# Pacing of the indirect scatter DMAs that place token rows into expert slots

A Trainium2 kernel in raw Bass, reviewed for correctness before it was run.

## The reference

~~~python
import numpy as np
import jax
import jax.numpy as jnp
def _softmax(x, axis=-1):
    return jax.nn.softmax(x, axis=axis)
def _gelu(x):
    return jax.nn.gelu(x, approximate=True)
def _silu(x):
    return jax.nn.silu(x)
def _sigmoid(x):
    return jax.nn.sigmoid(x)
def _layernorm(x, axis=-1, eps=1e-05):
    m = jnp.mean(x, axis=axis, keepdims=True)
    v = jnp.var(x, axis=axis, keepdims=True)
    return (x - m) / jnp.sqrt(v + eps)
def _scatter_add(tgt, idx, src, axis=0):
    return tgt.at[idx].add(src)
def _segment_sum(src, seg, n):
    return jax.ops.segment_sum(src, seg, n)
kernel_name = 'mk_adaln_attn_ffn_d1_seqx_r4_74dc9a'
def setup_inputs(seed: int=0):
    np.random.seed(seed)
    _w = jnp.asarray
    def _rec_inputs():
        import jax
        import jax.numpy as jnp
        _rk = jax.random.key(seed)
        x = -0.0003929 + 0.9999 * jax.random.normal(jax.random.fold_in(_rk, 1), (64, 64, 256), jnp.float32)
        _lenS = 64 - jax.random.randint(jax.random.fold_in(_rk, 7), (64,), 0, max(1, 64 // 4) + 1, jnp.int32)
        _lenS2 = 64 - jax.random.randint(jax.random.fold_in(_rk, 8), (64,), 0, max(1, 64 // 4) + 1, jnp.int32)
        itok_B_0_15 = jax.random.randint(jax.random.fold_in(_rk, 11), (64,), 0, 16, jnp.int32)
        itok_B_0_3 = jax.random.randint(jax.random.fold_in(_rk, 12), (64,), 0, 4, jnp.int32)
        return (x, itok_B_0_15, itok_B_0_3)
    x, itok_B_0_15, itok_B_0_3 = _rec_inputs()
    def _L0_cond_setup():
        import jax, jax.numpy as jnp
        import numpy as np
        INPUT_DIM = 256
        OUTPUT_DIM = 256
        NUM_CATEGORIES = 16
        B, S = (32, 128)
        key = jax.random.key(seed)
        kx, kw, kb, ki = jax.random.split(key, 4)
        k = 1.0 / np.sqrt(INPUT_DIM)
        x = jax.random.normal(kx, (B, S, INPUT_DIM), dtype=jnp.float32)
        weight = jax.random.uniform(kw, (NUM_CATEGORIES, INPUT_DIM, OUTPUT_DIM), dtype=jnp.float32, minval=-k, maxval=k)
        bias = jax.random.uniform(kb, (NUM_CATEGORIES, OUTPUT_DIM), dtype=jnp.float32, minval=-k, maxval=k)
        emb_ids = jax.random.randint(ki, (B,), 0, NUM_CATEGORIES, dtype=jnp.int64)
        return {'x': x, 'emb_ids': emb_ids, 'weight': weight, 'bias': bias}
    _L0_cond_all = _L0_cond_setup()
    _L0_cond_in = {k: v for k, v in _L0_cond_all.items() if k in ('weight', 'bias')}
    del _L0_cond_all
    def _L0_attn_setup():
        import jax, jax.numpy as jnp
        import numpy as np
        EMBED_DIM = 256
        NUM_HEADS = 16
        HEAD_DIM = EMBED_DIM // NUM_HEADS
        LORA_R = 8
        ALPHA = 1.0
        B, S = (2, 512)
        def lora_linear(x, W, b, A, Bm):
            return x @ W.T + b + x @ A.T @ Bm.T * (ALPHA / LORA_R)
        key = jax.random.key(seed)
        ks = jax.random.split(key, 20)
        d = {'x': jax.random.normal(ks[0], (B, S, EMBED_DIM), dtype=jnp.float32)}
        names = ['q', 'k', 'v', 'o']
        i = 1
        for n in names:
            d['W' + n] = jax.random.normal(ks[i], (EMBED_DIM, EMBED_DIM), jnp.float32) * 0.02
            i += 1
            d['b' + n] = jnp.zeros((EMBED_DIM,), jnp.float32)
            d['A' + n] = jax.random.normal(ks[i], (LORA_R, EMBED_DIM), jnp.float32) * 0.02
            i += 1
            d['B' + n] = jax.random.normal(ks[i], (EMBED_DIM, LORA_R), jnp.float32) * 0.02
            i += 1
        d['rezero'] = jnp.zeros((1,), jnp.float32) + 0.1
        return d
    _L0_attn_all = _L0_attn_setup()
    _L0_attn_in = {k: v for k, v in _L0_attn_all.items() if k in ('Wq', 'bq', 'Aq', 'Bq', 'Wk', 'bk', 'Ak', 'Bk', 'Wv', 'bv', 'Av', 'Bv', 'Wo', 'bo', 'Ao', 'Bo', 'rezero')}
    del _L0_attn_all
    def _L0_cond2_setup():
        import jax, jax.numpy as jnp
        import numpy as np
        D = 256
        RANK = 16
        ALPHA = 16.0
        SCALING = ALPHA / RANK
        N_LANG = 4
        B, S = (32, 512)
        key = jax.random.key(seed)
        k1, k2, k3, k4, k5 = jax.random.split(key, 5)
        x = jax.random.normal(k1, (B, S, D), dtype=jnp.float32)
        language_ids = jax.random.randint(k2, (B,), 0, N_LANG, dtype=jnp.int32)
        lora_A = jax.random.normal(k3, (N_LANG, RANK, D), dtype=jnp.float32) * 0.02
        lora_B = jax.random.normal(k4, (N_LANG, D, RANK), dtype=jnp.float32) * 0.02
        lang_embed = jax.random.normal(k5, (N_LANG, D), dtype=jnp.float32) * 0.02
        return {'x': x, 'language_ids': language_ids, 'lora_A': lora_A, 'lora_B': lora_B, 'lang_embed': lang_embed}
    _L0_cond2_all = _L0_cond2_setup()
    _L0_cond2_in = {k: v for k, v in _L0_cond2_all.items() if k in ('lora_A', 'lora_B', 'lang_embed')}
    del _L0_cond2_all
    def _L0_ffn_setup():
        import jax, jax.numpy as jnp
        import numpy as np
        D = 256
        E = 12
        HS = 2 * D
        HR = 3 * D
        TAU = 1.5
        def _geglu(h):
            a, g = jnp.split(h, 2, axis=-1)
            return a * jax.nn.gelu(g, approximate=False)
        key = jax.random.key(seed)
        ks = jax.random.split(key, 12)
        def xavier(k, shape):
            fan_in, fan_out = (shape[-2], shape[-1])
            lim = jnp.sqrt(6.0 / (fan_in + fan_out))
            return jax.random.uniform(k, shape, jnp.float32, -lim, lim)
        x = jax.random.normal(ks[0], (2, 256, D), jnp.float32)
        Ws1 = xavier(ks[1], (D, 2 * HS))
        bs1 = jnp.zeros((2 * HS,), jnp.float32)
        Ws2 = xavier(ks[2], (HS, D))
        bs2 = jnp.zeros((D,), jnp.float32)
        We1 = xavier(ks[3], (E, D, 2 * HR))
        be1 = jnp.zeros((E, 2 * HR), jnp.float32)
        We2 = xavier(ks[4], (E, HR, D))
        be2 = jnp.zeros((E, D), jnp.float32)
        Wr = xavier(ks[5], (D, E))
        br = jnp.zeros((E,), jnp.float32)
        return {'x': x, 'Ws1': Ws1, 'bs1': bs1, 'Ws2': Ws2, 'bs2': bs2, 'We1': We1, 'be1': be1, 'We2': We2, 'be2': be2, 'Wr': Wr, 'br': br}
    _L0_ffn_all = _L0_ffn_setup()
    _L0_ffn_in = {k: v for k, v in _L0_ffn_all.items() if k in ('Ws1', 'bs1', 'Ws2', 'bs2', 'We1', 'be1', 'We2', 'be2', 'Wr', 'br')}
    del _L0_ffn_all
    return {'x': x, 'itok_B_0_15': itok_B_0_15, 'itok_B_0_3': itok_B_0_3, 'L0_cond_weight': _L0_cond_in['weight'], 'L0_cond_bias': _L0_cond_in['bias'], 'L0_attn_Wq': _L0_attn_in['Wq'], 'L0_attn_bq': _L0_attn_in['bq'], 'L0_attn_Aq': _L0_attn_in['Aq'], 'L0_attn_Bq': _L0_attn_in['Bq'], 'L0_attn_Wk': _L0_attn_in['Wk'], 'L0_attn_bk': _L0_attn_in['bk'], 'L0_attn_Ak': _L0_attn_in['Ak'], 'L0_attn_Bk': _L0_attn_in['Bk'], 'L0_attn_Wv': _L0_attn_in['Wv'], 'L0_attn_bv': _L0_attn_in['bv'], 'L0_attn_Av': _L0_attn_in['Av'], 'L0_attn_Bv': _L0_attn_in['Bv'], 'L0_attn_Wo': _L0_attn_in['Wo'], 'L0_attn_bo': _L0_attn_in['bo'], 'L0_attn_Ao': _L0_attn_in['Ao'], 'L0_attn_Bo': _L0_attn_in['Bo'], 'L0_attn_rezero': _L0_attn_in['rezero'], 'L0_cond2_lora_A': _L0_cond2_in['lora_A'], 'L0_cond2_lora_B': _L0_cond2_in['lora_B'], 'L0_cond2_lang_embed': _L0_cond2_in['lang_embed'], 'L0_ffn_Ws1': _L0_ffn_in['Ws1'], 'L0_ffn_bs1': _L0_ffn_in['bs1'], 'L0_ffn_Ws2': _L0_ffn_in['Ws2'], 'L0_ffn_bs2': _L0_ffn_in['bs2'], 'L0_ffn_We1': _L0_ffn_in['We1'], 'L0_ffn_be1': _L0_ffn_in['be1'], 'L0_ffn_We2': _L0_ffn_in['We2'], 'L0_ffn_be2': _L0_ffn_in['be2'], 'L0_ffn_Wr': _L0_ffn_in['Wr'], 'L0_ffn_br': _L0_ffn_in['br']}
def reference(x, itok_B_0_15, itok_B_0_3, L0_cond_weight, L0_cond_bias, L0_attn_Wq, L0_attn_bq, L0_attn_Aq, L0_attn_Bq, L0_attn_Wk, L0_attn_bk, L0_attn_Ak, L0_attn_Bk, L0_attn_Wv, L0_attn_bv, L0_attn_Av, L0_attn_Bv, L0_attn_Wo, L0_attn_bo, L0_attn_Ao, L0_attn_Bo, L0_attn_rezero, L0_cond2_lora_A, L0_cond2_lora_B, L0_cond2_lang_embed, L0_ffn_Ws1, L0_ffn_bs1, L0_ffn_Ws2, L0_ffn_bs2, L0_ffn_We1, L0_ffn_be1, L0_ffn_We2, L0_ffn_be2, L0_ffn_Wr, L0_ffn_br):
    import jax
    import jax.numpy as jnp
    def _L0_cond_ref(x, emb_ids, weight, bias):
        import jax, jax.numpy as jnp
        import numpy as np
        INPUT_DIM = 256
        OUTPUT_DIM = 256
        NUM_CATEGORIES = 16
        B, S = (32, 128)
        ids = emb_ids.reshape(-1).astype(jnp.int32)
        w = weight[ids]
        b = bias[ids]
        return jnp.einsum('bsi,bij->bsj', x, w) + b[:, None, :]
    def _L0_attn_ref(x, Wq, bq, Aq, Bq, Wk, bk, Ak, Bk, Wv, bv, Av, Bv, Wo, bo, Ao, Bo, rezero):
        import jax, jax.numpy as jnp
        import numpy as np
        EMBED_DIM = 256
        NUM_HEADS = 16
        HEAD_DIM = EMBED_DIM // NUM_HEADS
        LORA_R = 8
        ALPHA = 1.0
        B, S = (2, 512)
        def lora_linear(x, W, b, A, Bm):
            return x @ W.T + b + x @ A.T @ Bm.T * (ALPHA / LORA_R)
        bsz, seq_len, _ = x.shape
        Q = lora_linear(x, Wq, bq, Aq, Bq).reshape(bsz, seq_len, NUM_HEADS, HEAD_DIM)
        K = lora_linear(x, Wk, bk, Ak, Bk).reshape(bsz, seq_len, NUM_HEADS, HEAD_DIM)
        V = lora_linear(x, Wv, bv, Av, Bv).reshape(bsz, seq_len, NUM_HEADS, HEAD_DIM)
        scores = jnp.einsum('bqhd,bkhd->bhqk', Q, K) / np.sqrt(HEAD_DIM).astype(np.float32)
        slopes = 0.5 ** jnp.arange(NUM_HEADS, dtype=jnp.float32)
        pos = jnp.arange(seq_len, dtype=jnp.float32)
        rel = pos[None, :] - pos[:, None]
        scores = scores + slopes[None, :, None, None] * rel[None, None, :, :]
        attn = jax.nn.softmax(scores, axis=-1)
        out = jnp.einsum('bhqk,bkhd->bqhd', attn, V).reshape(bsz, seq_len, EMBED_DIM)
        out = lora_linear(out, Wo, bo, Ao, Bo)
        return x + rezero * out
    def _L0_cond2_ref(x, language_ids, lora_A, lora_B, lang_embed):
        import jax, jax.numpy as jnp
        import numpy as np
        D = 256
        RANK = 16
        ALPHA = 16.0
        SCALING = ALPHA / RANK
        N_LANG = 4
        B, S = (32, 512)
        A = lora_A[language_ids]
        Bm = lora_B[language_ids]
        emb = lang_embed[language_ids]
        t = jnp.einsum('bsd,brd->bsr', x, A)
        lora_out = jnp.einsum('bsr,bdr->bsd', t, Bm) * SCALING
        return lora_out + emb[:, None, :]
    def _L0_ffn_ref(x, Ws1, bs1, Ws2, bs2, We1, be1, We2, be2, Wr, br):
        import jax, jax.numpy as jnp
        import numpy as np
        D = 256
        E = 12
        HS = 2 * D
        HR = 3 * D
        TAU = 1.5
        def _geglu(h):
            a, g = jnp.split(h, 2, axis=-1)
            return a * jax.nn.gelu(g, approximate=False)
        B, T, Dm = x.shape
        xf = x.reshape(-1, Dm)
        ys = _geglu(xf @ Ws1 + bs1) @ Ws2 + bs2
        logits = (xf @ Wr + br) / TAU
        top_val, top_idx = jax.lax.top_k(logits, 2)
        top_w = jax.nn.softmax(top_val, axis=-1)
        onehot = jax.nn.one_hot(top_idx, E, dtype=x.dtype)
        w = jnp.einsum('nke,nk->ne', onehot, top_w)
        h = jnp.einsum('nd,edh->enh', xf, We1) + be1[:, None, :]
        act = _geglu(h)
        yE = jnp.einsum('enh,ehd->end', act, We2) + be2[:, None, :]
        yr = jnp.einsum('end,ne->nd', yE, w)
        return (ys + yr).reshape(B, T, Dm)
    x = x + _L0_attn_ref(_L0_cond_ref(x, itok_B_0_15, L0_cond_weight, L0_cond_bias), L0_attn_Wq, L0_attn_bq, L0_attn_Aq, L0_attn_Bq, L0_attn_Wk, L0_attn_bk, L0_attn_Ak, L0_attn_Bk, L0_attn_Wv, L0_attn_bv, L0_attn_Av, L0_attn_Bv, L0_attn_Wo, L0_attn_bo, L0_attn_Ao, L0_attn_Bo, L0_attn_rezero)
    x = x + _L0_ffn_ref(_L0_cond2_ref(x, itok_B_0_3, L0_cond2_lora_A, L0_cond2_lora_B, L0_cond2_lang_embed), L0_ffn_Ws1, L0_ffn_bs1, L0_ffn_Ws2, L0_ffn_bs2, L0_ffn_We1, L0_ffn_be1, L0_ffn_We2, L0_ffn_be2, L0_ffn_Wr, L0_ffn_br)
    return x
_drawn_inputs = setup_inputs
def setup_inputs(seed=0):
    import zlib
    import numpy as np
    out = dict(_drawn_inputs(seed))
    spreads = {'L0_attn_bq': (0.0, 0.8),
     'L0_attn_bk': (0.0, 2.0),
     'L0_attn_bv': (0.0, 0.8),
     'L0_attn_bo': (0.0, 0.8),
     'L0_ffn_bs1': (0.0, 0.8),
     'L0_ffn_bs2': (0.0, 0.38),
     'L0_ffn_be1': (0.0, 0.8),
     'L0_ffn_be2': (0.0, 0.534),
     'L0_ffn_br': (0.0, 0.1)}
    factors = {'L0_attn_Wq': 8.0,
     'L0_attn_Aq': 8.0,
     'L0_attn_Bq': 8.0,
     'L0_attn_Wk': 8.0,
     'L0_attn_Ak': 8.0,
     'L0_attn_Bk': 8.0,
     'L0_attn_Wv': 8.0,
     'L0_attn_Av': 8.0,
     'L0_attn_Bv': 8.0,
     'L0_attn_Wo': 8.0,
     'L0_attn_Ao': 8.0,
     'L0_attn_Bo': 8.0,
     'L0_ffn_Ws1': 8.0,
     'L0_ffn_Ws2': 8.0,
     'L0_ffn_We1': 8.0,
     'L0_ffn_We2': 8.0}
    for name, (base, spread) in spreads.items():
        noise = np.random.default_rng([zlib.crc32(name.encode()), seed]).standard_normal(out[name].shape)
        drawn = base * np.exp(spread * noise) if base else spread * noise
        out[name] = jnp.asarray(drawn.astype(out[name].dtype))
    for name, factor in factors.items():
        out[name] = (out[name] * factor).astype(out[name].dtype)
    return out
~~~

## The kernel before

This version passed the check below.

Parts that the change does not touch are left out, as marked.

~~~python
import numpy as np
import concourse.bass as bass
from concourse import mybir
from contextlib import ExitStack
P = 128
B, S, D = 64, 64, 256
H, HD = 16, 16
NCAT, NLANG, RANK, LR = 16, 4, 16, 8
NE, HR, HS = 12, 768, 512
TAU = 1.5
TOK = B * S
NT = TOK // P
KC = D // P
U = 2 * P
NLR = NLANG * RANK
TW = NLR + NLANG + 1
TWP = 72
W_COL, ID_COL = TW, TW + 1
BW = TWP - NLR
RN = RANK + NE
NS = (2 * TOK + NE * (P - 1)) // P
NJ, NJS = HR // 2 // P, HS // 2 // P
CW = 2 * P
UNITS = NE * NJ + NJS
HH = NJ * P
E2 = HR // P * D
SCRATCH = 14240
RING = 6
YR = 3
NEG = -3.0e38
CONST_COLS = dict(ident=P, tri=P, kmask=2, kv=2, count_down=NE, tile_start=NT, slot_tile=NS,
                  block=NLANG * NE, past_high=1, past_mid=1, lang_row=1, one_row=1)
SMALL_COLS = dict(wr_raw=KC * NE, bq=KC, bk=KC, rz=1, wr=NE)
ALI = P + 4 * S
def adaln_attn_moe(nc, args, out):
    f32, bf16, i32, u32 = mybir.dt.float32, mybir.dt.bfloat16, mybir.dt.int32, mybir.dt.uint32
    ALU, ACT, AX = mybir.AluOpType, mybir.ActivationFunctionType, mybir.AxisListType
# ... lines 38 to 41 left out
    with ctx:
        def sb(name, shape, dt=f32):
            return ctx.enter_context(nc.sbuf_tensor(name, shape, dt))
        def sem(name):
            return ctx.enter_context(nc.semaphore(name))
        x2_dram = nc.dram_tensor("x2_dram", [TOK, D], f32).ap()
        slot_rows = nc.dram_tensor("slot_rows", [NS * P, TWP], f32).ap()
# ... lines 49 to 169 left out
        ps = ctx.enter_context(nc.psum_tensor("ps", [P, 8, 512], f32))
# ... lines 171 to 188 left out
        d_stage = [sem(f"d_stage{j}") for j in range(NJ)]
        d_w2, d_be2, d_scatter, gate_col = sem("d_w2"), sem("d_be2"), sem("d_scatter"), sem("gate_col")
        merge_ps, merge_sb, r_gap, r_exp, r_chosen, r_rank, r_slots, r_gates, r_done = [sem(n) for n in (
            "merge_ps", "merge_sb", "r_gap", "r_exp", "r_chosen", "r_rank", "r_slots", "r_gates", "r_done")]
# ... lines 193 to 195 left out
        (rowT_ps, rowT_sb, h_ps, g_ok, act_ok, gb_ok, y_ps, y_ok) = [sem(n) for n in (
            "rowT_ps", "rowT_sb", "h_ps", "g_ok", "act_ok", "gb_ok", "y_ps", "y_ok")]
        d_out_low, d_out_high, d_dummy = [sem(n) for n in ("d_out_low", "d_out_high", "d_dummy")]
        sh_ps, shg_ok, sha_ok, shy_ps, comb_ok = [sem(n) for n in ("sh_ps", "shg_ok", "sha_ok", "shy_ps", "comb_ok")]
        first_loads = [
            (consts[:, :], a["consts"]), (small, a["small"]), (ali_f, a["alibi"]),
            (aT.rearrange("p c l n -> p (c l n)"), a["lora_aT"]), (a_rows, a["lora_a"]), (ba[:, :, :].rearrange("p c n -> p (c n)"), a["lora_ba"]),
            (lang_i[:, :], a["lang_of"]), (lang_b[:, :], a["lang_rows"]), (bv_half, a["bv_half"]), (bo_bc, a["bo_rows"])]
        ALL_FIRST = 16 * len(first_loads)
        PROJECTIONS = (1, 2, 0, 3)
        def turn(i, odd):
            return 8 * i + (8 if odd else 16)
        overlap = [e for e in range(NE) if (e + 1) * E2 > SCRATCH]
        low_tiles = -(-(NE * E2 - SCRATCH) // D)
        def copy_first(engine, copy, t, s, j):
            e = engine.value_load(expert_of[0:1, ds(t, 1)], min_val=0, max_val=NE - 1)
            copy(w1x[s % 2][:, j * CW:(j + 1) * CW], w1m[:, ds(e * (NJ * CW) + j * CW, CW)]).then_inc(w1x_ok[j], 1)
        n_merge = UNITS
        block = ctx.enter_context(nc.Block())
        @block.sync
        def _(sp):
            sp.dma_start(cat_i[:, :], a["itok_B_0_15"].unsqueeze(0)).then_inc(d_cat, 16)
            def load_first(j, src):
                sp.dma_start(stage_w[j].rearrange("p c r n -> p (c r n)"), src).then_inc(d_stage[j], 16)
            def first_of(e, j):
                return a["we1"][ds(e, 1), j, :, :].rearrange("o p n -> (o p) n")
            def load_x(i, s):
                sp.dma_start(x_in[s], a["x_both"][ds(i, 1), :, :].rearrange("o p n -> (o p) n")).then_inc(d_x[s], 16)
            def load_condition(i, s):
                for b in range(2):
                    cat = sp.value_load(cat_i[0:1, ds(i * 2 + b, 1)], min_val=0, max_val=NCAT - 1)
                    sp.dma_start(cond_w[s][:, b].rearrange("p c n -> p (c n)"), a["cond_w"][ds(cat, 1), :, :].rearrange(
                        "o p n -> (o p) n")).then_inc(d_cw[s], 16)
                    sp.dma_start(cond_bias[s][b * S:(b + 1) * S, :], a["L0_cond_bias"][ds(cat, 1), :].rearrange(
                        "o n -> (o n)").partition_broadcast(S)).then_inc(d_cb[s], 16)
            def load_tile(i, odd):
                if not (isinstance(i, int) and i < 2):
                    sp.wait_ge(xbo_sb, i - 1)
                    sp.wait_ge(c_ok, i - 1)
                load_x(i, int(odd))
                load_condition(i, int(odd))
            def load_be1(g):
                sp.dma_start(l_be1, a["be1_rows"][ds(g, 1), :, :].rearrange("o p n -> (o p) n")).then_inc(d_be1, 16)
            load_x(0, 0)
            for n in PROJECTIONS[0:2]:
                sp.dma_start(wm[n].rearrange("p c n -> p (c n)"), a["wT"][n]).then_inc(d_wT[n], 16)
            sp.wait_ge(d_cat, 16)
            load_condition(0, 0)
            for n in PROJECTIONS[2:]:
                sp.dma_start(wm[n].rearrange("p c n -> p (c n)"), a["wT"][n]).then_inc(d_wT[n], 16)
            sp.dma_start(bs2_bc[:, :], a["bs2_rows"]).then_inc(d_bs2, 16)
            load_tile(1, True)
            for j in range(NJS):
                load_first(j, a["ws1"][j])
            load_be1(0)
            load_tile(2, False)
            load_first(2, first_of(0, 2))
            load_tile(3, True)
            sp.dma_start(ws2[:, :, :].rearrange("p k n -> p (k n)"), a["ws2"]).then_inc(d_ws2, 16)
            for i in range(1, 3):
                load_tile(i + 3, i == 2)
                sp.wait_ge(merge_ps, i)
                load_first(i - 1, first_of(0, i - 1))
            def two_steps(e, more):
                i = 2 * e + 3
                load_tile(i + 3, False)
                sp.wait_ge(l_sum, e + 1)
                load_be1(e + 1)
                if more:
                    for j in (0, 1):
                        sp.wait_ge(merge_ps, 3 * e + (j + 3))
                        load_first(j, first_of(e + 1, j))
                load_tile(i + 4, True)
                if more:
                    sp.wait_ge(merge_ps, 3 * e + 5)
                    load_first(2, first_of(e + 1, 2))
            with sp.Fori(0, NE - 1) as e:
                two_steps(e, True)
            two_steps(NE - 1, False)
            for i in range(2 * NE + 3, NT - 3):
                load_tile(i + 3, i % 2 == 0)
            sp.wait_ge(lg_sb, NT)
            sp.wait_ge(kept_t, NT)
            sp.wait_ge(kept_x2, NT)
            sp.wait_ge(tT_sb, NT)
            def store_out(n):
                sp.wait_ge(comb_ok, n + 1)
                sp.dma_start(out_rows[n * P:(n + 1) * P, :], x2res[:, n * D:(n + 1) * D]).then_inc(
                    d_out_low if n < low_tiles else d_out_high, 16)
            def load_second(e):
                sp.dma_start(arena[:, e * E2:(e + 1) * E2], a["we2"][e]).then_inc(d_w2, 16)
            for u in range(NT // 2):
                if u < overlap[0]:
                    load_second(u)
                for v in range(2):
                    store_out(2 * u + v)
                if 2 * u + 2 == low_tiles + low_tiles % 2:
                    sp.wait_ge(d_out_low, 16 * low_tiles)
                    for e in overlap:
                        load_second(e)
                if u == NT // 2 - 3:
                    sp.wait_ge(r_done, 1)
                    sp.dma_start(be2_bc[:, :], a["L0_ffn_be2"].rearrange("e n -> (e n)").partition_broadcast(P)
                                 ).then_inc(d_be2, 16)
            def load_rows(t, s):
                if not (isinstance(t, int) and t < RING):
                    sp.wait_ge(d_add, 16 * t - 16 * (RING - 1))
                sp.dma_start(s_row[s], slot_rows[ds(t * P, P), :]).then_inc(d_row[s], 16)
            sp.wait_ge(d_scatter, 16 * 2 * NT)
            for s in range(RING):
                load_rows(s, s)
            with sp.Fori(1, NS // RING) as q:
                for s in range(RING):
                    load_rows(RING * q + s, s)
            for s in range(NS % RING):
                load_rows(NS - NS % RING + s, s)
        @block.gpsimd
        def _(pool):
            nc.gpsimd.memset(ones_b[:, :], 1.0).then_inc(s_ones, 1)
            nc.gpsimd.memset(lrows[:, :, :], 0.0).then_inc(s_zero, 1)
            for s in range(2):
                nc.gpsimd.memset(vD[s], 0.0).then_inc(s_zero, 1)
            nc.gpsimd.memset(ones_f, 1.0).then_inc(s_zero, 1)
            def residual(i, odd):
                s = int(odd)
                pool.wait_ge(d_x[s], turn(i, odd))
                if not (isinstance(i, int) and i < 2):
                    pool.wait_ge(x2_sb, i - 1)
                nc.gpsimd.tensor_tensor(x_res[s], x_in[s][:, 0:D], bo_rz, ALU.add).then_inc(xbo_sb, 1)
            def residual_c(i, odd):
                s = int(odd)
                pool.wait_ge(c_ok, i + 1)
                pool.wait_ge(xbo_sb, i + 1)
                nc.gpsimd.tensor_tensor(x_res[s], x_res[s], c_sb, ALU.add).then_inc(xres_sb, 1)
            def keep(i, odd):
                pool.wait_ge(x2_sb, i + 1)
                nc.gpsimd.tensor_tensor(x2res[:, ds(i * D, D)], x2[int(odd)], bs2_bc[:, :], ALU.add).then_inc(kept_x2, 1)
                pool.wait_ge(t_sb, i + 1)
                nc.gpsimd.tensor_copy(lrows[:, ds(i, 1), 0:NLR].rearrange("p o (l r) -> p (o l) r", l=NLANG),
                                      trow[:, 0]).then_inc(kept_t, 1)
            def cut_bias(g, units, dst):
                n = units * P
                pool.wait_ge(d_be1, 16 * g + 16)
                pool.wait_ge(merge_sb, 3 * g + 2)
                nc.gpsimd.tensor_tensor(l_ps[:, 0:n], l_ps[:, 0:n], l_be1[:, 0:n], ALU.add).then_inc(l_sum, 1)
                pool.wait_ge(l_sum, g + 1)
                nc.gpsimd.tensor_tensor(l_high[:, 0:n], l_ps[:, 0:n], col["past_high"].to_broadcast([P, n]),
                                        ALU.mult).then_inc(l_cut, 1)
                pool.wait_ge(l_cut, 4 * g + 1)
                nc.gpsimd.tensor_tensor(l_rest[:, 0:n], l_ps[:, 0:n], l_high[:, 0:n], ALU.subtract).then_inc(l_cut, 1)
                pool.wait_ge(l_cut, 4 * g + 2)
                nc.gpsimd.tensor_tensor(l_mid[:, 0:n], l_rest[:, 0:n], col["past_mid"].to_broadcast([P, n]),
                                        ALU.mult).then_inc(l_cut, 1)
                pool.wait_ge(l_cut, 4 * g + 3)
                nc.gpsimd.tensor_tensor(dst, l_rest[:, 0:n], l_mid[:, 0:n], ALU.subtract).then_inc(l_cut, 1)
            nc.gpsimd.memset(be2_bc[:, 0:TWP + D], 0.0).then_inc(s_pad, 1)
            nc.gpsimd.iota(tok_id[:, :], pattern=[[P, NT + 1]], base=0, channel_multiplier=1).then_inc(s_id, 1)
            pool.wait_ge(s_zero, 1)
            pool.wait_ge(s_id, 1)
            pool.wait_ge(s_pad, 1)
            nc.gpsimd.tensor_copy(zero_row[:, ID_COL:ID_COL + 1].bitcast(i32), tok_id[:, NT:NT + 1]).then_inc(s_pad, 1)
            nc.gpsimd.tensor_copy(lrows[:, :, ID_COL:ID_COL + 1].rearrange("p t o -> p (t o)").bitcast(i32),
                                  tok_id[:, 0:NT]).then_inc(s_id, 1)
            nc.gpsimd.memset(lrows[:, :, TW - 1:TW], 1.0).then_inc(s_id, 1)
            pool.wait_ge(s_hot, 1)
            nc.gpsimd.tensor_copy(lrows[:, :, NLR:NLR + NLANG], lang_hot).then_inc(s_id, 1)
            residual(0, False)
            residual(1, True)
            residual_c(0, False)
            residual_c(1, True)
            pool.wait_ge(s_pad, 2)
            pool.dma_start(slot_rows.rearrange("(t p) n -> p t n", p=P),
                           zero_row.unsqueeze(1).to_broadcast([P, NS, TWP])).then_inc(d_zero, 16)
            pool.dma_start(out_rows[TOK:TOK + P, :], zero_out).then_inc(d_dummy, 16)
            def tile_steps(i, odd, last=False):
                if not last:
                    residual(i + 1, not odd)
                    residual_c(i + 1, not odd)
                keep(i - 1, not odd)
            pool.wait_ge(d_bs2, 16)
            tile_steps(1, True)
            tile_steps(2, False)
            cut_bias(0, NJS, w1b[:, NE * NJ * P:])
            with pool.Fori(0, NE) as e:
                tile_steps(2 * e + 3, True)
                tile_steps(2 * e + 4, False)
                cut_bias(e + 1, NJ, w1b[:, ds(e * (NJ * P), NJ * P)])
            for i in range(2 * NE + 3, NT):
                tile_steps(i, i % 2 == 1, last=(i == NT - 1))
            keep(NT - 1, True)
            pool.wait_ge(kept_t, NT)
            pool.wait_ge(s_id, 4)
            pool.wait_ge(d_zero, 16)
            pool.wait_ge(r_gates, 1)
            for k in range(2):
                pool.wait_ge(r_slots, k + 1)
                nc.gpsimd.tensor_copy(lrows[:, :, W_COL:W_COL + 1].rearrange("p t o -> p (t o)"),
                                      gate[:, k, :]).then_inc(gate_col, 1)
                pool.wait_ge(gate_col, k + 1)
                for i in range(NT):
                    pool.indirect_dma_start(slot_rows, bass.IndirectOffsetOnAxis(slot[:, k, i:i + 1], 0),
                                            lrows[:, i, :], None).then_inc(d_scatter, 16)
                pool.wait_ge(d_scatter, 16 * NT * (k + 1))
            def add_rows(t, s):
                pool.wait_ge(y_ok, t + 1)
                if t > 0:
                    pool.wait_ge(d_add, 16 * t)
                pool.wait_ge(d_dummy, 16)
                pool.indirect_dma_start(out_rows,
                                        bass.IndirectOffsetOnAxis(s_row[s][:, ID_COL:ID_COL + 1].bitcast(u32), 0),
                                        y_sb[t % YR], None, compute_op=ALU.add).then_inc(d_add, 16)
            def copy_last(t):
                copy_first(pool, nc.gpsimd.tensor_copy, t, t, 2)
                e = pool.value_load(expert_of[0:1, ds(t, 1)], min_val=0, max_val=NE - 1)
                nc.gpsimd.tensor_copy(w1bx[t % 2].bitcast(bf16), w1b[:, ds(e * (NJ * P), NJ * P)]).then_inc(w1bx_ok, 1)
            pool.wait_ge(r_done, 1)
            pool.wait_ge(sh_ps, 2 * (TOK // U))
            pool.wait_ge(l_cut, 4 * (NE + 1))
            for t in range(2):
                copy_last(t)
            pool.wait_ge(d_out_low, 16 * low_tiles)
            pool.wait_ge(d_out_high, 16 * (NT - low_tiles))
            for t in range(NS):
                if t + 2 < NS:
                    pool.wait_ge(h_ps, 2 * t + 2)
                    copy_last(t + 2)
                if t > 0:
                    add_rows(t - 1, (t - 1) % RING)
            add_rows(NS - 1, (NS - 1) % RING)
            pool.wait_ge(d_add, 16 * NS)
        @block.scalar
        def _(act):
            copy = nc.scalar.copy
            for n in range(4):
                act.dma_start(low[32 * n:32 * n + LR, :], a["low"][n]).then_inc(d_low, 16)
            for dst, src in first_loads:
                act.dma_start(dst, src).then_inc(d_first, 16)
            def merge_copy(n, j, at_col, cut_before=None):
                act.wait_ge(merge_ps, n + 1)
                if cut_before is not None:
                    act.wait_ge(l_cut, cut_before)
                copy(w1m[:, ds(at_col, CW)], ps[:, 6, 0:CW])
                copy(l_ps[:, j * P:(j + 1) * P], ps[:, 6, CW:CW + P]).then_inc(merge_sb, 1)
            act.wait_ge(s_sp1, 1)
            copy(wr[0:NLR + NLANG, :], ps[0:NLR + NLANG, 6, 0:NE]).then_inc(s_sp1c, 1)
            act.wait_ge(s_hot, 1)
            def cT_copy(i):
                act.wait_ge(cT_ps, i + 1)
                copy(cT, ps[:, 5, 0:D].rearrange("p (c n) -> p c n", c=KC)).then_inc(cT_sb, 1)
            def q_copy(i):
                act.wait_ge(q_ps, i + 1)
                for m in range(KC):
                    last = nc.scalar.activation(qT[:, m, :], ps[:, 5, D + m * P:D + (m + 1) * P], ACT.Identity,
                                                bias=bq_quarter[:, m:m + 1], scale=0.25)
                last.then_inc(q_sb, 1)
            def exps(i):
                act.wait_ge(shift_sb, i + 1)
                nc.scalar.activation(probs, probs, ACT.Exp).then_inc(prob_sb, 1)
            def pT_copy(i):
                act.wait_ge(pT_ps, 2 * i + 1)
                copy(probsT[:, 0:4, :].rearrange("p a n -> p (a n)"), ps[:, 0, :]).then_inc(pTa_sb, 1)
            def oT_copy(i):
                act.wait_ge(oT_ps, i + 1)
                copy(oT, ps[:, 7, 0:D].rearrange("p (c n) -> p c n", c=KC)).then_inc(oT_sb, 1)
            def x2T_copy(i):
                act.wait_ge(x2T_ps, i + 1)
                copy(x2T, ps[:, 7, 0:D].rearrange("p (c n) -> p c n", c=KC)).then_inc(x2T_sb, 1)
            def tT_copy(i):
                act.wait_ge(tT_ps, i + 1)
                copy(ltT[:, ds(i * P, P)], ps[:, 7, 0:P]).then_inc(tT_sb, 1)
            def expert_unit(e, j):
                return dict(n=3 * e + (2 + j), j=j, at_col=e * (NJ * CW) + j * CW,
                            cut_before=4 * e + 4 if j == 0 else None)
            def tile_steps(i, first=False, merge_a=None, merge_b=None):
                one_more = not isinstance(i, int) or i + 1 < NT
                if one_more:
                    cT_copy(i + 1)
                if not first:
                    oT_copy(i - 1)
                if merge_a:
                    merge_copy(**merge_a)
                exps(i)
                if one_more:
                    q_copy(i + 1)
                pT_copy(i)
                if not first:
                    x2T_copy(i - 1)
                if merge_b:
                    merge_copy(**merge_b)
                if not first:
                    tT_copy(i - 1)
            cT_copy(0)
            q_copy(0)
            tile_steps(0, first=True)
            for j in range(NJS):
                tile_steps(1 + j, merge_b=dict(n=j, j=j, at_col=(NE * NJ + j) * CW))
            with act.Fori(0, NE) as e:
                i = 2 * e + 3
                tile_steps(i, merge_a=expert_unit(e, 0), merge_b=expert_unit(e, 1))
                tile_steps(i + 1, merge_b=expert_unit(e, 2))
            for i in range(2 * NE + 3, NT):
                tile_steps(i)
            def shared_gelu(u):
                for hf in range(2):
                    act.wait_ge(sh_ps, 2 * u + (hf + 1))
                    nc.scalar.activation(sh_g[hf], ps[:, 2 + hf, :], ACT.Gelu).then_inc(shg_ok, 1)
            oT_copy(NT - 1)
            x2T_copy(NT - 1)
            tT_copy(NT - 1)
            shared_gelu(0)
            shared_gelu(1)
            act.wait_ge(r_gap, 1)
            nc.scalar.activation(r_d, r_d, ACT.Exp).then_inc(r_exp, 1)
            shared_gelu(2)
            with act.Fori(3, TOK // U) as u:
                shared_gelu(u)
            def widen(t, s, arrived):
                act.wait_ge(d_row[s], arrived)
                if not isinstance(t, int) or t > 1:
                    act.wait_ge(rowT_ps, t - 1)
                copy(s_wide[s % 2][:, 0:P].rearrange("p (d n) -> p d n", d=2),
                     s_row[s][:, 0:NLR].unsqueeze(1).to_broadcast([P, 2, NLR]))
                copy(s_wide[s % 2][:, P:2 * P].rearrange("p (d n) -> p d n", n=BW),
                     s_row[s][:, NLR:TWP].unsqueeze(1).to_broadcast([P, P // BW, BW])).then_inc(wide_ok, 1)
            def gelus(t, s):
                for hf in range(2):
                    act.wait_ge(h_ps, 2 * t + (hf + 1))
                    nc.scalar.activation(g_sb[hf], ps[:, 2 + hf, 0:HH], ACT.Gelu).then_inc(g_ok, 1)
            def routed_tiles(q, last=False):
                left = NS % RING if last else RING + 2
                for s in range(min(left, RING)):
                    t = RING * q + s
                    gelus(t, s)
                    if s + 2 < left:
                        copy_first(act, copy, t + 2, s, 0)
                        widen(t + 2, (s + 2) % RING, 16 * q + (16 if s + 2 < RING else 32))
            act.wait_ge(r_done, 1)
            act.wait_ge(sh_ps, 2 * (TOK // U))
            for t in range(2):
                copy_first(act, copy, t, t, 0)
            for t in range(2):
                widen(t, t, 16)
            routed_tiles(0)
            with act.Fori(1, NS // RING) as q:
                routed_tiles(q)
            routed_tiles(NS // RING, last=True)
        @block.vector
        def _(dve):
            links = [0]
            def link(ins):
                links[0] += 1
                ins.then_inc(chain, 1)
                dve.wait_ge(chain, links[0])
            V = nc.vector
            dve.wait_ge(d_first, ALL_FIRST)
            V.tensor_copy(ali, ali_f).then_inc(s_const, 1)
            V.tensor_copy(tri_b[:, :], col["tri"]).then_inc(s_const, 1)
            V.tensor_copy(lang_tmp, lang_b[:, :])
            link(V.tensor_copy(lang_f, lang_i[:, :]))
            V.tensor_scalar(langB[:, :], lang_tmp, col["lang_row"], col["one_row"], ALU.is_equal, ALU.add)
            for lang in range(NLANG):
                V.tensor_scalar(lang_hot[:, :, lang], lang_f, float(lang), None, ALU.is_equal)
            dve.wait_ge(s_zero, 3)
            for s in range(2):
                for h in range(2):
                    V.tensor_copy(vD[s][:, :, :, 32 + h],
                                  col["kv"][:, h:h + 1].unsqueeze(2).to_broadcast([P, 2, 8]))
            V.tensor_scalar(bq_quarter, bq_col, 0.25, None, ALU.mult)
            V.tensor_scalar(bo_rz, bo_bc, rz, None, ALU.mult).then_inc(s_hot, 1)
            dve.wait_ge(s_hot, 1)
            def low_rank_weight(at, n):
                dve.wait_ge(s_mrg, at + 1)
                dve.wait_ge(d_wT[n], 16)
                flat = wm[n].rearrange("p c n -> p (c n)")
                ins = V.scalar_tensor_tensor(out=flat, in0=ps[:, n, :], scalar=1.0 / LR, in1=flat,
                                             op0=ALU.mult, op1=ALU.add)
                if n < 3:
                    ins.then_inc(s_mrgc, 1)
                else:
                    link(ins)
                    V.tensor_scalar(flat, flat, rz, None, ALU.mult).then_inc(s_mrgc, 1)
            def c_add(i, odd):
                s = int(odd)
                dve.wait_ge(c_ps, i + 1)
                dve.wait_ge(d_cb[s], 2 * turn(i, odd))
                if not isinstance(i, int) or i > 0:
                    dve.wait_ge(xres_sb, i)
                V.tensor_tensor(c_sb, ps[:, 5, 0:D], cond_bias[s], ALU.add).then_inc(c_ok, 1)
            def k_spread(i):
                dve.wait_ge(kv_ps, i + 1)
                for m in range(KC):
                    last = V.scalar_tensor_tensor(
                        out=kD[:, m], in0=ps[:, 4, m * P:(m + 1) * P].unsqueeze(1).to_broadcast([P, 2, P]),
                        scalar=bk_col[:, m:m + 1], in1=col["kmask"].unsqueeze(2).to_broadcast([P, 2, P]),
                        op0=ALU.add, op1=ALU.mult)
                last.then_inc(k_sb, 1)
            def v_spread(i, odd):
                for h in range(2):
                    r = slice(h * S, (h + 1) * S)
                    last = V.tensor_tensor(
                        vD[int(odd)][r, :, :, h * HD:(h + 1) * HD],
# ... lines 597 to 1217 left out
def kernel(**inputs):
# ... lines 1219 to 1224 left out
    for name, arr in given.items():
        arr = np.ascontiguousarray(arr)
        arrays[f"in_{name}_dram"] = arr
        args[name] = nc.dram_tensor(f"in_{name}_dram", arr.shape, mybir.dt.from_np(arr.dtype),
                                    kind="ExternalInput").ap()
    out = nc.dram_tensor("out_0_dram", (TOK + P, D), mybir.dt.float32, kind="ExternalOutput").ap()
# ... lines 1231 to 1234 left out
~~~

## The change

The gpsimd queue issues 64 indirect DMAs, two choices times 32 token tiles, that scatter rows of `lrows` into `slot_rows`. This version bounds how many of them are outstanding. Before issuing scatter number `k * NT + i`, the queue waits until all but one of the earlier scatters are counted on `d_scatter`, so about two are in flight and the software descriptor ring stays shallow. The full waits at the end of each choice, and the one on the sync queue, stay as they were.

~~~diff
--- before.py
+++ after.py
@@ -392,8 +392,10 @@
                 nc.gpsimd.tensor_copy(lrows[:, :, W_COL:W_COL + 1].rearrange("p t o -> p (t o)"),
                                       gate[:, k, :]).then_inc(gate_col, 1)
                 pool.wait_ge(gate_col, k + 1)
                 for i in range(NT):
+                    if k * NT + i >= 2:
+                        pool.wait_ge(d_scatter, 16 * (k * NT + i - 1))
                     pool.indirect_dma_start(slot_rows, bass.IndirectOffsetOnAxis(slot[:, k, i:i + 1], 0),
                                             lrows[:, i, :], None).then_inc(d_scatter, 16)
                 pool.wait_ge(d_scatter, 16 * NT * (k + 1))
             def add_rows(t, s):
~~~

## The check

The check is the build for the chip, then a run in the instruction-level simulator with its race detector on. The run must end, and the outputs must be finite and agree with the reference within bounds. The ways it can end:

A. it passes
B. a data race: two accesses to the same memory (SBUF, PSUM or DRAM) that nothing orders, a PSUM bank conflict among them
C. a semaphore race: a wait that different increments can meet, or an increment or clear that is not ordered with a wait and can change what the wait sees
D. deadlock or hang: instructions wait on each other for ever, whether the build finds the cycle, the simulator stops, or the run times out
E. NaN or inf turns up in an output or on the way
F. wrong values: finite, but they differ from the reference by more than the check allows
G. a read of memory that was never written or still holds another tile's data, or an access out of bounds
H. the build refuses the kernel: no space, an operand or instruction that the hardware rules do not allow, or a check of the builder such as low-precision accumulation
I. the chip stops the program with an error

## The review, before the run

Only the scatter loop on the gpsimd queue changes, so the memory traffic is that of the version that passed. What is new is a family of waits on `d_scatter`.

**Semaphore `d_scatter` (least trust).** Every scatter adds 16 with `.then_inc(d_scatter, 16)`. NT = 4096 / 128 = 32, so 64 scatters share this one semaphore. Write n = k * NT + i. Before scatter n the new wait asks for 16 * (n - 1), while scatters 0 to n - 1 have already been issued.

- n = 2: scatters 0 and 1 are outstanding, the count can reach 32, and the wait is for 16. Scatter 0 complete gives 16, but so does scatter 1 complete with scatter 0 still running. Eight engine increments from each also give 16.
- n = 3: the wait is for 32 and three scatters are issued. Even if the previous wait is read as "scatter 0 done", scatters 1 and 2 are both open, and either supplies the missing 16.
- The same holds for n = 4 to 31. At n = 32 and 33 the targets are 496 and 512, both covered by the full wait after k = 0. From n = 34 to 63 the ambiguity returns.

No wait orders the completion of two scatters that are both open on the Pool queue. The Trainium skill's page "DMA: Bandwidth & Descriptors" says that DMAs through one queue may finish out of order, and that two in flight on one semaphore can satisfy a wait meant for the first. The new wait therefore has no unique set of increments behind it.

The old waits avoided this. `pool.wait_ge(d_scatter, 16 * NT * (k + 1))` and the sync queue's `sp.wait_ge(d_scatter, 16 * 2 * NT)` each ask for everything issued so far, so only one set of increments meets them.

The visible code elsewhere follows the same rule:
- `d_row[s]`, `d_x[s]`, `d_stage[j]` and `d_wT[n]` are split by slot or load.
- `d_out_low` and `d_out_high` are split so that the wait for 17 low tiles is not met by the eighteenth store.
- `add_rows` waits for `16 * t` before issuing add t, so one add is open at a time.

The new loop is the exception. It would be unambiguous with one semaphore per parity, or with a wait for 16 * n.

**Would the ambiguity matter to data?** No. The new wait only throttles: within one choice each scatter has its own `slot[:, k, i:i + 1]` and `lrows[:, i, :]`. Data correctness rests on the full waits. A detector that looks only at bytes, or that treats the Pool queue as completing in order, would accept the code. That is the main route to a pass.

**`lrows` reuse.** The k = 1 `tensor_copy` into `W_COL` comes after the full wait for k = 0, so no scatter is still reading the column. Safe.

**`slot_rows`.** Zero filling is ordered by `pool.wait_ge(d_zero, 16)`. Reads in `load_rows` follow the sync queue's wait for 1024. Safe and unchanged.

**Deadlock.** The target 16 * (n - 1) is always below the 16 * n already issued. The increments come from DMAs that need no further gpsimd instruction, so every wait can be met. The largest new target is 16 * 62 = 992, under the final 1024.

**Counts.** The total stays 64 * 16 = 1024. The first two scatters skip the wait, so no target is zero or negative.

**Shapes, dtypes, uninitialised reads, numerics.** No operand changed. `gate_col`, `r_slots` and `r_gates` are waited for as before.

**Space and build.** The change adds 62 waits and no memory. `i` and `k` are Python integers, so every target is a constant.

Chances: A 0.26, B 0.03, C 0.66, D 0.02, E 0.00, F 0.01, G 0.00, H 0.01, I 0.01.

Forecast: C.

## The result

The version failed with a semaphore race.

~~~text
SemaphoreRace: Pool (I-1063) waits for semaphore $172 d_scatter >= 16, which can be met by Pool (I-1057) (incremented it to 16) and also by Pool (I-1060) (incremented it to 32): on hardware the wait may pass after either.
~~~

## The repair

A later version passed the same check. Against the failing version:

~~~diff
--- before.py
+++ after.py
@@ -181,19 +181,20 @@
         s_zero, s_id, s_pad = sem("s_zero"), sem("s_id"), sem("s_pad")
         chain = sem("chain")
         (c_ps, c_ok, cT_ps, cT_sb, xbo_sb, xres_sb, q_ps, q_sb, kv_ps, k_sb, v_sb, s_ps, max_sb, shift_sb,
          prob_sb, pT_ps, pTa_sb, pTv_sb, o_ps, rsum_sb, o_sb, oT_ps, oT_sb, att_ps, x2_sb, x2T_ps, x2T_sb,
          t_ps, t_sb, tT_ps, tT_sb, lg_sb, kept_t, kept_x2) = [sem(n) for n in (
              "c_ps c_ok cT_ps cT_sb xbo_sb xres_sb q_ps q_sb kv_ps k_sb v_sb s_ps max_sb shift_sb "
              "prob_sb pT_ps pTa_sb pTv_sb o_ps rsum_sb o_sb oT_ps oT_sb att_ps x2_sb x2T_ps x2T_sb "
              "t_ps t_sb tT_ps tT_sb lg_sb kept_t kept_x2").split()]
         d_stage = [sem(f"d_stage{j}") for j in range(NJ)]
-        d_w2, d_be2, d_scatter, gate_col = sem("d_w2"), sem("d_be2"), sem("d_scatter"), sem("gate_col")
+        d_w2, d_be2, gate_col = sem("d_w2"), sem("d_be2"), sem("gate_col")
+        d_scatter = [sem(f"d_scatter{h}") for h in range(2)]
         merge_ps, merge_sb, r_gap, r_exp, r_chosen, r_rank, r_slots, r_gates, r_done = [sem(n) for n in (
             "merge_ps", "merge_sb", "r_gap", "r_exp", "r_chosen", "r_rank", "r_slots", "r_gates", "r_done")]
         d_row = [sem(f"d_row{s}") for s in range(RING)]
         d_add = sem("d_add")
         w1x_ok, w1bx_ok, wide_ok = [sem(f"w1x_ok{j}") for j in range(NJ)], sem("w1bx_ok"), sem("wide_ok")
         (rowT_ps, rowT_sb, h_ps, g_ok, act_ok, gb_ok, y_ps, y_ok) = [sem(n) for n in (
             "rowT_ps", "rowT_sb", "h_ps", "g_ok", "act_ok", "gb_ok", "y_ps", "y_ok")]
         d_out_low, d_out_high, d_dummy = [sem(n) for n in ("d_out_low", "d_out_high", "d_dummy")]
         sh_ps, shg_ok, sha_ok, shy_ps, comb_ok = [sem(n) for n in ("sh_ps", "shg_ok", "sha_ok", "shy_ps", "comb_ok")]
@@ -295,19 +296,20 @@
                         load_second(e)
                 if u == NT // 2 - 3:
                     sp.wait_ge(r_done, 1)
                     sp.dma_start(be2_bc[:, :], a["L0_ffn_be2"].rearrange("e n -> (e n)").partition_broadcast(P)
                                  ).then_inc(d_be2, 16)
             def load_rows(t, s):
                 if not (isinstance(t, int) and t < RING):
                     sp.wait_ge(d_add, 16 * t - 16 * (RING - 1))
                 sp.dma_start(s_row[s], slot_rows[ds(t * P, P), :]).then_inc(d_row[s], 16)
-            sp.wait_ge(d_scatter, 16 * 2 * NT)
+            for h in range(2):
+                sp.wait_ge(d_scatter[h], 16 * NT)
             for s in range(RING):
                 load_rows(s, s)
             with sp.Fori(1, NS // RING) as q:
                 for s in range(RING):
                     load_rows(RING * q + s, s)
             for s in range(NS % RING):
                 load_rows(NS - NS % RING + s, s)
         @block.gpsimd
         def _(pool):
@@ -387,23 +389,25 @@
             pool.wait_ge(s_id, 4)
             pool.wait_ge(d_zero, 16)
             pool.wait_ge(r_gates, 1)
             for k in range(2):
                 pool.wait_ge(r_slots, k + 1)
                 nc.gpsimd.tensor_copy(lrows[:, :, W_COL:W_COL + 1].rearrange("p t o -> p (t o)"),
                                       gate[:, k, :]).then_inc(gate_col, 1)
                 pool.wait_ge(gate_col, k + 1)
                 for i in range(NT):
-                    if k * NT + i >= 2:
-                        pool.wait_ge(d_scatter, 16 * (k * NT + i - 1))
+                    sent = (k * NT + i) // 2
+                    if sent > 0:
+                        pool.wait_ge(d_scatter[i % 2], 16 * sent)
                     pool.indirect_dma_start(slot_rows, bass.IndirectOffsetOnAxis(slot[:, k, i:i + 1], 0),
-                                            lrows[:, i, :], None).then_inc(d_scatter, 16)
-                pool.wait_ge(d_scatter, 16 * NT * (k + 1))
+                                            lrows[:, i, :], None).then_inc(d_scatter[i % 2], 16)
+                for h in range(2):
+                    pool.wait_ge(d_scatter[h], 8 * NT * (k + 1))
             def add_rows(t, s):
                 pool.wait_ge(y_ok, t + 1)
                 if t > 0:
                     pool.wait_ge(d_add, 16 * t)
                 pool.wait_ge(d_dummy, 16)
                 pool.indirect_dma_start(out_rows,
                                         bass.IndirectOffsetOnAxis(s_row[s][:, ID_COL:ID_COL + 1].bitcast(u32), 0),
                                         y_sb[t % YR], None, compute_op=ALU.add).then_inc(d_add, 16)
             def copy_last(t):
~~~

## Why

The fault is the pair of lines added to the scatter loop: `if k * NT + i >= 2:` and `pool.wait_ge(d_scatter, 16 * (k * NT + i - 1))`. They ask a semaphore shared by all scatters for less than has already been issued on it.

Write n = k * NT + i. Each scatter adds 16 through `.then_inc(d_scatter, 16)`. When the wait before scatter n runs, n scatters have been issued and up to 16 * n can arrive, but the target is 16 * (n - 1). One scatter's worth of increments may be missing, and the semaphore cannot say whose.

The target 16 occurs only at n = 2, that is k = 0, i = 2. So I-1063 is the instruction that makes that wait, and I-1057 and I-1060 are scatters 0 and 1, the only two issued before it. The tool saw scatter 0 bring the count to 16 and scatter 1 bring it to 32. No line orders their completions, because the first two trips issue without any wait. If scatter 1 finishes first, it brings the count to 16 by itself. The wait therefore has two possible releasers, which is what the message states.

The same arithmetic applies at n = 3 to 31 and n = 34 to 63. At n = 32 and 33 the targets 496 and 512 are already covered by the full wait after k = 0. The tool printed one wait, so the others rest on the arithmetic.

The old waits were sound. `pool.wait_ge(d_scatter, 16 * NT * (k + 1))` and the sync queue's `sp.wait_ge(d_scatter, 16 * 2 * NT)` are full waits: the first asks for every increment issued up to that point, the second for every increment the kernel ever makes on the semaphore.

The repair makes `d_scatter` a list of two semaphores. The lines that cure the fault are `.then_inc(d_scatter[i % 2], 16)` and `pool.wait_ge(d_scatter[i % 2], 16 * sent)` with `sent = (k * NT + i) // 2`. NT = 32 is even, so `i % 2` is the parity of n and `sent` is exactly the number of earlier scatters on that semaphore. Each wait now asks for all that has been issued there, and only scatter n - 2 can still be open on it. At n = 2 it waits for 16 on `d_scatter[0]`, which only scatter 0 has incremented.

This is a cure and not a silencing. The wait now proves that scatter n - 2 has completed, so at most two scatters are in flight after each issue.

The remaining lines only carry the split through. Each semaphore receives 32 * 16 = 512 in total, hence `sp.wait_ge(d_scatter[h], 16 * NT)` for both. After choice k each holds 256 * (k + 1), hence `8 * NT * (k + 1)`. The declaration is edited for the same reason.

A wait for `16 * n` on the single semaphore would also be unambiguous, with one scatter open at a time; that form was not run. The evidence does not settle whether the pacing is needed at all: the unpaced version passed this check.

## On a chip

The ambiguity is real on a chip: the Trainium skill's page "DMA: Bandwidth & Descriptors" says a wait can be met by the early engine completions of a later DMA on the same semaphore. By the code the harm would be a looser limit on scatters in flight, not wrong data, because the `lrows` rewrite and the `slot_rows` reads still sit behind full waits. No chip run is shown.

## The review in hindsight

The forecast was right, and the step that decided it was the n = 2 line: two scatters outstanding, a wait for 16, and either scatter able to supply it. The tool named that same wait and those same two increments.

Comparing each wait's target with everything issued so far also separated the new waits from the old full ones. The review also cleared n = 32 and 33, because the full wait after k = 0 already covers their targets; this rests on the arithmetic, as the tool printed one wait only.

The review named the weak point of its own case: the wait guards no data, so a checker that looked only at bytes would have passed it. The checker judges the wait itself, so that route to a pass was closed. One of the two remedies offered, one semaphore per parity, is the form the repair took.

## What to carry to other kernels

When a wait is added to limit how many DMAs are in flight, compare its target with the total of all increments already issued on that semaphore. If the target is lower, no earlier wait already covers it, and several of those DMAs are still open and unordered, different completions can meet it; this check failed such a wait although it guards no data. Give each in-flight slot its own semaphore and wait for everything issued on it. When a semaphore is split, recount every other wait on it, including those on other queues.
